# Multi-layer graph network: normalised neighbour sums, MLP, batch norm, residual output

A Trainium2 kernel in raw Bass, and a series of changes to it. Each change is traced through the code, then its result is given.

The first Block splits node indices into low and high codes, builds a degree histogram on the Tensor engine from one-hot tiles, and derives degree factors and an edge table; `countsT` and `hT` hold many short-lived views at this stage. A second Block works on edge windows, with a path for irregular inputs selected by `flag_row`. The last Block runs the layers: the Tensor engine transposes node features, sums neighbours through `countsT` and applies the MLP in seven column chunks, while the Vector engine scales the sums and gathers batch-norm statistics and the Scalar engine normalises. Inside a Block, ordering between engines and DMAs is written by hand with counting semaphores. Chains of dependent Vector instructions are ordered by `link` and `chain`, which signal and wait after each instruction.

## The inputs

The reference program's inputs, by name, type and shape:

~~~text
x: float32 [3125, 256]
src: int32 [53125]
dst: int32 [53125]
edge_attr_4: float32 [53125, 4]
L0_gnn_mlp_w: float32 [5, 512, 256]
L0_gnn_mlp_b: float32 [5, 256]
L0_gnn_ew1: float32 [5, 1, 128]
L0_gnn_ew2: float32 [5, 3, 128]
L0_gnn_bn_g: float32 [5, 256]
L0_gnn_bn_b: float32 [5, 256]
~~~

## The kernel

This version passes the check below. Parts that the changes do not touch are left out, as marked.

~~~python
import concourse.bass as bass
from concourse import mybir
from contextlib import ExitStack
def gnn_program(nc, x, src, dst, edge_attr, mlp_w, mlp_b, ew1, ew2, bn_g, bn_b, out):
    f32, f16, i32 = mybir.dt.float32, mybir.dt.float16, mybir.dt.int32
    ALU, ACT, AX = mybir.AluOpType, mybir.ActivationFunctionType, mybir.AxisListType
    P = 128
    N, D = x.shape
    E = src.shape[0]
    K_ATTR = edge_attr.shape[1]
    L = mlp_w.shape[0]
    HALVES = D // P
    BLOCKS = -(-N // P)
    TAIL = N - (BLOCKS - 1) * P
    LO, HI = 64, 49
    NP = LO * HI
    WIN = 16
    NW = NP // WIN
    WQ = LO // WIN
    WKEYS = BLOCKS * WIN
    WT = 3
    CAP = WT * P
    UN = 4
    CH = 448
    NCH = NP // CH
    LAST_CH = N - (NCH - 1) * CH
    EPP = 420
    EP = P * EPP
    ROWS = E // EPP
    REST = E - ROWS * EPP
    PAD_DST = 4000
    GRP = 2
    HALF = EP // GRP
    LC = 480
    LSTEPS = HALF // LC
    HCH = 70
    HSTEPS = EPP // HCH
    TW = 8
    DSCALE = 1024.0
    HSCALE = 256.0
    EPS = 1e-5
    BQ = 5
    NBQ = BLOCKS // BQ
# ... lines 44 to 47 left out
    with ctx:
        ctx.enter_context(nc.allow_non_contiguous_dma(reason="short tables, once"))
        def sb(name, shape, dt):
            return ctx.enter_context(nc.sbuf_tensor(name, shape, dt))
        def sem(name):
            return ctx.enter_context(nc.semaphore(name))
        edge_table = nc.dram_tensor("edge_table", [EP, TW], f32).ap()
        src_lo_dram = nc.dram_tensor("src_lo_dram", [EP], f16).ap()
        src_hi_dram = nc.dram_tensor("src_hi_dram", [EP], f16).ap()
        src_factor_dram = nc.dram_tensor("src_factor_dram", [EP], f32).ap()
        dst_factor_dram = nc.dram_tensor("dst_factor_dram", [NP], f32).ap()
        starts_dram = nc.dram_tensor("starts_dram", [NW], i32).ap()
        countsT = sb("countsT", [P, BLOCKS * NP], f16)
        hT = sb("hT", [P, HALVES * NP], f32)
        hs = sb("hs", [P, BLOCKS * 2 * D], f16)
        work = sb("work", [P, 2816], f32)
# ... lines 64 to 72 left out
        flag_row = sb("flag_row", [1, 1], i32)
        edge_buf = sb("edge_buf", [P, UN, WT, TW], f32)
        dcol = sb("dcol", [P, BLOCKS], f32)
        ewt = sb("ewt", [P, D], f32)
        aff = sb("aff", [P, 3, L * HALVES], f32)
        stats = sb("stats", [P, HALVES * NCH * 6], f32)
        small = sb("small", [P, 24], f32)
        mv = sb("mv", [P, 4 * BLOCKS], f32)
        mv_a = sb("mv_a", [P, 2 * BLOCKS], f32)
        def early(lo, n, dt=f16):
            view = countsT[:, lo:lo + n]
            return view if dt == f16 else view.bitcast(dt)
        lo_bc = early(0, HALF)
        hi_bc = early(HALF, HALF)
        at = GRP * HALF
        oh_lo = early(at, 2 * HCH * LO).rearrange("p (b t v) -> p b t v", b=2, v=LO)
        oh_hi = early(at + 2 * HCH * LO, 2 * HCH * HI).rearrange("p (b t v) -> p b t v", b=2, v=HI)
        factor_rows = early(at, 2 * 2 * 4 * LC, f32).rearrange("p (b n) -> p b n", b=2)
        picked = early(at + 16 * LC, 2 * 2 * LC, f32).rearrange("p (b n) -> p b n", b=2)
        table_at = at + 2 * HCH * (LO + HI)
        table_tile = early(table_at, 2 * EPP * TW, f32).rearrange("p (e w) -> p e w", w=TW)
        assert 20 * LC <= 2 * HCH * (LO + HI) and table_at + 2 * EPP * TW <= BLOCKS * NP
        hs_f = hs[:, :].bitcast(f32)
        src_f = hs_f[:, 0:EPP]
        dst_f = hs_f[:, EPP:2 * EPP]
        src_i = hs_f[:, 2 * EPP:3 * EPP].bitcast(i32)
        dst_i = hs_f[:, 3 * EPP:4 * EPP].bitcast(i32)
        tmp_i = hs_f[:, 4 * EPP:5 * EPP].bitcast(i32)
        next_i = hs_f[:, 5 * EPP:6 * EPP].bitcast(i32)
        attr16 = hs_f[:, 6 * EPP:10 * EPP].bitcast(f16).rearrange("p (e k) -> p e k", k=2 * K_ATTR)
        all_dst = hs_f[:, 10 * EPP:10 * EPP + NP // 2].bitcast(f16)
        all_src = hs_f[:, 10 * EPP + NP // 2:10 * EPP + NP // 2 + P // 2].bitcast(f16)
        x_tiles = hs_f[:, 0:BLOCKS * D].rearrange("p (i f) -> p i f", i=BLOCKS)
        attr = hT[:, 0:EPP * K_ATTR].rearrange("p (e k) -> p e k", k=K_ATTR)
        q = EPP * K_ATTR
        src_factor = hT[:, q:q + EPP]
        src_lo = hT[:, q + EPP:q + EPP + EPP // 2].bitcast(f16)
        src_hi = hT[:, q + EPP + EPP // 2:q + 2 * EPP].bitcast(f16)
        dst_lo = hT[:, q + 2 * EPP:q + 2 * EPP + EPP // 2].bitcast(f16)
        dst_hi = hT[:, q + 2 * EPP + EPP // 2:q + 3 * EPP].bitcast(f16)
# ... lines 113 to 121 left out
        group_of = hT[:, q2 + 512:q2 + 514]
        lanes = hT[:, q2 + 514:q2 + 515]
        lane_lo = hT[:, q2 + 515:q2 + 516]
        lane_hi = hT[:, q2 + 516:q2 + 517]
        steps5 = hT[:, q2 + 520:q2 + 525]
# ... lines 127 to 132 left out
        dblk = hT[:, q2 + 600:q2 + 600 + P].bitcast(f16).rearrange("p (s c) -> p s c", s=2)
        assert q2 + 600 + P <= HALVES * NP
        attr_sums = hT[0:K_ATTR, 0:NP]
        attr_parts = hT[0:K_ATTR, NP:2 * NP].bitcast(f16).rearrange("p (s n) -> p s n", s=2)
        work16 = work[:, :].bitcast(f16)
        oh_key = work16[:, 0:2 * WT * WKEYS].rearrange("p (b k v) -> p b k v", b=2, k=WT)
# ... lines 139 to 145 left out
        banks = [ctx.enter_context(nc.psum_tensor(f"bank{n}", [P, 512], f32)) for n in range(8)]
        s_pads, s_src, s_dst, s_next, s_attr = (sem(n) for n in ("s_pads", "s_src", "s_dst", "s_next", "s_attr"))
        s_iota, s_ident0, s_ident = sem("s_iota"), sem("s_ident0"), sem("s_ident")
        s_dve1, s_codes, s_codes_out, s_bc = sem("s_dve1"), sem("s_codes"), sem("s_codes_out"), sem("s_bc")
        s_hist_oh, s_hist_mm, s_hist, s_deg, s_rep = (sem(n) for n in ("s_hist_oh", "s_hist_mm", "s_hist", "s_deg", "s_rep"))
# ... lines 151 to 153 left out
        s_rowf, s_rowf_out = sem("s_rowf"), sem("s_rowf_out")
        s_match, s_look, s_picked, s_reduced, s_rows = (sem(n) for n in ("s_match", "s_look", "s_picked", "s_reduced", "s_rows"))
        s_rows_out = [sem("s_rows_out0"), sem("s_rows_out1")]
        s_factor, s_table, s_table_out, s_z = sem("s_factor"), sem("s_table"), sem("s_table_out"), sem("s_z")
        def edges_in(eng, tile, flat, count, signal):
            full, rest = count // EPP, count % EPP
            eng.dma_start(tile[0:full], flat[0:full * EPP].rearrange("(p e) -> p e", e=EPP)).then_inc(signal, 16)
            eng.dma_start(tile[full:full + 1, 0:rest], flat[full * EPP:count].unsqueeze(0)).then_inc(signal, 16)
        with nc.Block() as block:
            @block.gpsimd
            def _(pool):
                nc.gpsimd.memset(dst_i, PAD_DST)
                nc.gpsimd.memset(src_i, 0)
                nc.gpsimd.memset(next_i, PAD_DST)
                nc.gpsimd.memset(attr, 0.0).then_inc(s_pads, 1)
                nc.gpsimd.iota(iota_row[:, :], [[1, CH]], base=0, channel_multiplier=0,
                               allow_small_or_imprecise_dtypes=True)
                nc.gpsimd.iota(lanes, [[0, 1]], base=0, channel_multiplier=1, allow_small_or_imprecise_dtypes=True)
                nc.gpsimd.iota(steps5, [[WIN, 5]], base=0, channel_multiplier=0, allow_small_or_imprecise_dtypes=True)
                nc.gpsimd.iota(win_node[:, :], [[WIN, NW]], base=0, channel_multiplier=0,
                               allow_small_or_imprecise_dtypes=True)
                nc.gpsimd.iota(win_key[:, :], [[WKEYS, NW]], base=0, channel_multiplier=0,
                               allow_small_or_imprecise_dtypes=True).then_inc(s_iota, 1)
                nc.gpsimd.memset(zeros16[:, :], 0.0)
                nc.gpsimd.memset(ident[:, :], 0.0).then_inc(s_ident0, 1)
                pool.wait_ge(s_ident0, 1)
                nc.gpsimd.affine_select(out=ident[:, :], in_=ident[:, :], compare_op=ALU.not_equal, fill=1.0,
                                        base=0, pattern=[[-1, P]], channel_multiplier=1).then_inc(s_ident, 1)
            @block.sync
            def _(sp):
                sp.wait_ge(s_pads, 1)
                edges_in(sp, dst_i, dst, E, s_dst)
                edges_in(sp, src_i, src, E, s_src)
                edges_in(sp, next_i, dst[1:E], E - 1, s_next)
                sp.dma_start(attr[0:ROWS], edge_attr[0:ROWS * EPP, :].rearrange("(p e) k -> p e k", e=EPP)
                             ).then_inc(s_attr, 16)
                sp.dma_start(attr[ROWS:ROWS + 1, 0:REST], edge_attr[ROWS * EPP:E, :].unsqueeze(0)).then_inc(s_attr, 16)
# ... lines 191 to 193 left out
                sp.wait_ge(s_codes_out, 32)
                for g in range(GRP):
                    sp.dma_start(lo_bc[g * LO:(g + 1) * LO],
                                 src_lo_dram[g * HALF:(g + 1) * HALF].partition_broadcast(LO)).then_inc(s_bc, 16)
# ... lines 198 to 205 left out
                with sp.Fori(0, LSTEPS // 8) as k:
                    for b in range(2):
                        sp.wait_ge(s_rows, k * 8 + 4 * b + 4)
                        sp.dma_start(src_factor_dram.rearrange("(g s n) -> g s n", g=GRP, n=4 * LC)
                                     [:, bass.ds(2 * k + b, 1), :].rearrange("g s n -> g (s n)"),
                                     factor_rows[0:GRP, b, :]).then_inc(s_rows_out[b], 16)
                for b in range(2):
                    sp.wait_ge(s_rows_out[b], 16 * (LSTEPS // 8))
                sp.dma_start(src_factor, src_factor_dram.rearrange("(p e) -> p e", e=EPP)).then_inc(s_factor, 16)
                sp.wait_ge(s_table, 1)
                sp.dma_start(edge_table.rearrange("(p e) w -> p (e w)", e=EPP),
                             table_tile.rearrange("p e w -> p (e w)")).then_inc(s_table_out, 16)
                sp.wait_ge(s_starts_in, 16)
                sp.wait_ge(s_rowf_out, 16)
                sp.wait_ge(s_table_out, 16)
            @block.vector
            def _(dve):
                steps = [0]
                def link(ins):
                    steps[0] += 1
                    ins.then_inc(s_dve1, 1)
                    dve.wait_ge(s_dve1, steps[0])
# ... lines 228 to 233 left out
                link(nc.vector.tensor_copy(dst_lo, tmp_i))
                link(nc.vector.tensor_scalar(tmp_i, dst_i, 6, None, ALU.logical_shift_right))
                link(nc.vector.tensor_copy(dst_hi, tmp_i))
                def hist(t0, b):
                    nc.vector.tensor_tensor(
                        oh_lo[:, b], iota_row[:, 0:LO].unsqueeze(1).broadcast_to([P, HCH, LO]),
                        dst_lo[:, bass.ds(t0, HCH)].unsqueeze(2).broadcast_to([P, HCH, LO]), ALU.is_equal)
                    nc.vector.tensor_tensor(
                        oh_hi[:, b], iota_row[:, 0:HI].unsqueeze(1).broadcast_to([P, HCH, HI]),
                        dst_hi[:, bass.ds(t0, HCH)].unsqueeze(2).broadcast_to([P, HCH, HI]), ALU.is_equal
                    ).then_inc(s_hist_oh, 1)
                for b in range(2):
                    hist(b * HCH, b)
                with dve.Fori(1, HSTEPS // 2) as k:
                    for b in range(2):
                        dve.wait_ge(s_hist_mm, 2 * k + b - 1)
                        hist((2 * k + b) * HCH, b)
                dve.wait_ge(s_src, 32)
                link(nc.vector.tensor_copy(src_f, src_i))
                link(nc.vector.tensor_scalar(tmp_i, src_i, LO - 1, None, ALU.bitwise_and))
                link(nc.vector.tensor_copy(src_lo, tmp_i))
                link(nc.vector.tensor_scalar(tmp_i, src_i, 6, None, ALU.logical_shift_right))
                nc.vector.tensor_copy(src_hi, tmp_i).then_inc(s_codes, 1)
                dve.wait_ge(s_codes, 1)
                link(nc.vector.tensor_scalar(tmp_i, src_i, P - 1, None, ALU.bitwise_and))
                link(nc.vector.tensor_copy(table_tile[:, :, 1], tmp_i))
                link(nc.vector.tensor_scalar(tmp_i, src_i, 7, None, ALU.logical_shift_right))
                link(nc.vector.scalar_tensor_tensor(table_tile[:, :, 0], dst_f, float(BLOCKS), tmp_i, ALU.mult, ALU.add))
                link(nc.vector.tensor_copy(table_tile[:, :, 2], dst_f))
                dve.wait_ge(s_next, 32)
                link(nc.vector.tensor_tensor(disorder, dst_i, next_i, ALU.is_gt))
                link(nc.vector.reduce_sum(bad, disorder, AX.X))
                nc.vector.memset(ones_t, 1.0)
                nc.vector.memset(ones1, 1.0)
                nc.vector.memset(dblk, 0.0)
                nc.vector.memset(dcol[:, :], 0.0)
                link(nc.vector.tensor_scalar(group_of[:, 1:2], lanes, float(HI), None, ALU.is_ge))
                nc.vector.tensor_scalar(group_of[:, 0:1], group_of[:, 1:2], -1.0, 1.0, ALU.mult, ALU.add)
                link(nc.vector.scalar_tensor_tensor(lane_hi, group_of[:, 1:2], -float(HI), lanes, ALU.mult, ALU.add))
                link(nc.vector.tensor_scalar(lane_lo, lanes, float(LO), None, ALU.is_ge))
                link(nc.vector.scalar_tensor_tensor(lane_lo, lane_lo, -float(LO), lanes, ALU.mult, ALU.add))
                link(nc.vector.tensor_scalar(below[0:LO], steps5[0:LO], lane_lo[0:LO], None, ALU.is_gt))
                link(nc.vector.tensor_tensor(within[0:LO], below[0:LO, 1:5], below[0:LO, 0:4], ALU.subtract))
                dve.wait_ge(s_ident, 1)
                nc.vector.tensor_copy(twice[0:LO, 0:LO], ident[0:LO, 0:LO])
                link(nc.vector.tensor_copy(twice[0:LO, LO:P], ident[0:LO, 0:LO]))
                dve.wait_ge(s_hist, 1)
                nc.vector.tensor_copy(t3[0:LO], banks[0][0:LO, 0:HI]).then_inc(s_deg, 1)
                dve.wait_ge(s_rep, 1)
                link(nc.vector.tensor_copy(deg, banks[1][:, 0:HI]))
                link(nc.vector.tensor_tensor_scan(t1[0:WQ], ones_t[0:WQ], banks[2][0:WQ, 0:HI], 0.0, ALU.mult, ALU.add))
                link(nc.vector.tensor_tensor(t1[0:WQ], t1[0:WQ], banks[2][0:WQ, 0:HI], ALU.subtract))
                link(nc.vector.tensor_tensor(t1[0:WQ], t1[0:WQ], banks[3][0:WQ, 0:HI], ALU.add))
                nc.vector.tensor_copy(starts_i[0:WQ], t1[0:WQ]).then_inc(s_starts, 1)
                link(nc.vector.tensor_scalar(t2[0:WQ], banks[4][0:WQ, 0:HI], float(CAP), None, ALU.is_gt))
                link(nc.vector.reduce_sum(bad4[0:WQ], t2[0:WQ], AX.X))
                link(nc.vector.tensor_tensor(bad[0:WQ], bad[0:WQ], bad4[0:WQ], ALU.add))
                nc.vector.tensor_copy(bad, bad).then_inc(s_bad, 1)
                nc.vector.tensor_scalar(t1, deg, 1.0, None, ALU.max).then_inc(s_clamped, 1)
                dve.wait_ge(s_clamped, 1)
                dve.wait_ge(s_sqrt, 1)
                link(nc.vector.reciprocal(dinv, t2))
                link(nc.vector.tensor_tensor(t3, dinv, dinv, ALU.mult))
                link(nc.vector.tensor_tensor(t3, t3, t1, ALU.mult))
                link(nc.vector.tensor_scalar(t3, t3, -0.5, 1.5, ALU.mult, ALU.add))
                link(nc.vector.tensor_tensor(dinv, dinv, t3, ALU.mult))
                link(nc.vector.tensor_scalar(t3, deg, 0.0, None, ALU.is_gt))
                link(nc.vector.tensor_tensor(dinv, dinv, t3, ALU.mult))
                nc.vector.tensor_scalar(t3, dinv, 1.0 / HSCALE, None, ALU.mult).then_inc(s_rowf, 1)
                nc.vector.tensor_scalar(dcol[0:LO, 0:BLOCKS], dinv[0:LO, 0:HI:2], HSCALE, None, ALU.mult)
                nc.vector.tensor_scalar(dcol[LO:P, 0:BLOCKS - 1], dinv[LO:P, 1:HI:2], HSCALE, None, ALU.mult)
                link(nc.vector.tensor_scalar(t1, dinv, DSCALE, None, ALU.mult))
                for g in range(GRP):
                    r = slice(g * LO, (g + 1) * LO)
                    link(nc.vector.tensor_copy(dblk[r, 0, g * HI:(g + 1) * HI], t1[r]))
# ... lines 309 to 312 left out
                nc.vector.tensor_copy(flag_row[:, :], banks[5][0:1, 0:1])
                dve.wait_ge(s_bc, 16 * 2 * GRP)
                with dve.Fori(0, 7) as k:
                    part = lo_bc[:, bass.ds(k * (HALF // 7), HALF // 7)]
                    nc.vector.tensor_scalar(part, part, lane_lo, None, ALU.is_equal).then_inc(s_match, 1)
                with dve.Fori(0, LSTEPS // 8) as k:
                    for j in range(8):
# ... lines 320 to 322 left out
                        nc.vector.scalar_tensor_tensor(
                            picked[0:GRP * HI, j % 2], hi_bc[0:GRP * HI, bass.ds(n * LC, LC)], lane_hi[0:GRP * HI],
                            banks[j % 2][0:GRP * HI, 0:LC], ALU.is_equal, ALU.mult).then_inc(s_picked, 1)
                dve.wait_ge(s_attr, 32)
                dve.wait_ge(s_factor, 16)
                link(nc.vector.tensor_tensor(attr, attr, src_factor.unsqueeze(2).broadcast_to([P, EPP, K_ATTR]), ALU.mult))
                link(nc.vector.tensor_copy(attr16[:, :, 0:K_ATTR], attr))
                link(nc.vector.tensor_tensor(attr16[:, :, K_ATTR:2 * K_ATTR], attr, attr16[:, :, 0:K_ATTR], ALU.subtract))
                nc.vector.tensor_copy(table_tile[:, :, 4:8], attr16.bitcast(f32)).then_inc(s_table, 1)
            @block.scalar
            def _(act):
                act.wait_ge(s_clamped, 1)
                nc.scalar.activation(t2, t1, ACT.Sqrt).then_inc(s_sqrt, 1)
                def rows(k, first):
                    for j in range(8):
                        if j % 4 == 0 and not first:
                            act.wait_ge(s_rows_out[j // 4], k * 16)
                        act.wait_ge(s_reduced, k * 8 + j + 3)
                        nc.scalar.copy(factor_rows[0:GRP, j // 4, (j % 4) * LC:(j % 4 + 1) * LC],
                                       banks[2 + j % 2][0:GRP, 0:LC]).then_inc(s_rows, 1)
                rows(0, True)
                with act.Fori(1, LSTEPS // 8) as k:
                    rows(k, False)
            @block.tensor
            def _(pe):
                pe.wait_ge(s_ident, 1)
                nc.tensor.matmul(banks[0][0:LO, 0:HI], zeros16[:, 0:LO], zeros16[:, 0:HI], start=True, stop=False)
                with pe.Fori(0, HSTEPS // 2) as k:
# ... lines 351 to 356 left out
                nc.tensor.matmul(banks[0][0:LO, 0:HI], zeros16[:, 0:LO], zeros16[:, 0:HI], start=False,
                                 stop=True).then_inc(s_hist, 1)
                pe.wait_ge(s_deg, 1)
                nc.tensor.matmul(banks[1][:, 0:HI], twice[0:LO, :], t3[0:LO], start=True, stop=True)
                nc.tensor.matmul(banks[2][0:WQ, 0:HI], below[0:LO, 4:5].broadcast_to([LO, WQ]), t3[0:LO], start=True, stop=True)
                nc.tensor.matmul(banks[3][0:WQ, 0:HI], below[0:LO, 0:WQ], t3[0:LO], start=True, stop=True)
                nc.tensor.matmul(banks[4][0:WQ, 0:HI], within[0:LO], t3[0:LO], start=True, stop=True).then_inc(s_rep, 1)
                pe.wait_ge(s_bad, 1)
                nc.tensor.matmul(banks[5][0:1, 0:1], bad, ones1, start=True, stop=True).then_inc(s_badsum, 1)
                pe.wait_ge(s_dblk, 1)
                pe.wait_ge(s_match, 7)
                pe.sem_inc(s_reduced, 2)
                def look(n, j):
                    if j >= 2:
                        pe.wait_ge(s_picked, n - 1)
                    for s in range(2):
                        last = nc.tensor.matmul(banks[j % 2][0:GRP * HI, 0:LC], dblk[:, s, 0:GRP * HI],
                                                lo_bc[:, bass.ds(n * LC, LC)], start=(s == 0), stop=(s == 1))
                    last.then_inc(s_look, 1)
                with pe.Fori(0, LSTEPS // 8) as k:
                    look(k * 8, 0)
                    for j in range(8):
# ... lines 379 to 383 left out
                        nc.tensor.matmul(banks[2 + j % 2][0:GRP, 0:LC], group_of[0:GRP * HI], picked[0:GRP * HI, j % 2],
                                         start=True, stop=True).then_inc(s_reduced, 1)
                    pe.wait_ge(s_rows, k * 8 + 8)
        s_edges = [sem(f"s_edges{j}") for j in range(UN)]
# ... lines 388 to 390 left out
        with nc.Block() as block:
# ... lines 392 to 397 left out
                    def fetch(k, first):
                        for j in range(UN):
                            w = UN * k + j
                            start = sp.value_load(starts_row[0:1, bass.ds(w, 1)], min_val=0, max_val=E)
                            if not first:
                                sp.wait_ge(s_window, w - UN + 1)
                            sp.dma_start(edge_buf[:, j].rearrange("p k w -> p (k w)"),
                                         edge_table[bass.ds(start, CAP), :].rearrange("(p k) w -> p (k w)", k=WT)
                                         ).then_inc(s_edges[j], 16)
# ... lines 407 to 418 left out
                    def all_edges(first, t, node0):
                        dve.wait_ge(s_all_mm, first)
                        for c in range(NCH):
                            last = nc.vector.tensor_scalar(all_dst[:, c * CH:(c + 1) * CH], iota_row[:, :], float(c * CH),
                                                           dst_f[:, bass.ds(t, 1)], ALU.add, ALU.is_equal)
                        if node0 is not None:
                            last = nc.vector.tensor_scalar(all_src, iota_row[:, 0:P], node0,
                                                           src_f[:, bass.ds(t, 1)], ALU.add, ALU.is_equal)
                        last.then_inc(s_all_oh, 1)
# ... lines 428 to 457 left out
            def _(pe):
                irregular = pe.value_load(flag_row[0:1, 0:1])
                with pe.If(irregular > 0):
                    def all_edges(base, lhsT, rows):
                        for c in range(NCH):
                            nc.tensor.matmul(banks[c][0:rows, 0:CH], zeros16[:, 0:rows], zeros16[:, :], start=True, stop=False)
                        with pe.Fori(0, EPP) as t:
                            pe.wait_ge(s_all_oh, base + t + 1)
                            parts = lhsT(t)
                            for w in parts:
# ... lines 468 to 541 left out
        EWR = slice(LO, LO + 2 * K_ATTR)
        x_again = countsT[:, 0:2 * BLOCKS * D].bitcast(f32).rearrange("p (i f) -> p i f", i=BLOCKS)
        out_tiles = countsT[:, 2 * BLOCKS * D:4 * BLOCKS * D].bitcast(f32).rearrange("p (i f) -> p i f", i=BLOCKS)
        def nodes(i):
            return P if i < BLOCKS - 1 else TAIL
        with nc.Block() as block:
            @block.sync
            def _(sp):
                sp.dma_start(x_tiles[:, 0:BLOCKS - 1], x[0:(BLOCKS - 1) * P, :].rearrange("(i p) f -> p i f", p=P)).then_inc(s_x, 16)
                sp.dma_start(x_tiles[0:TAIL, BLOCKS - 1], x[(BLOCKS - 1) * P:N, :]).then_inc(s_x, 16)
                for n, v in enumerate((mlp_b, bn_g, bn_b)):
                    sp.dma_start(aff[:, n, :], v.rearrange("l (f p) -> p (l f)", p=P)).then_inc(s_aff, 16)
                sp.wait_ge(s_lnz, 1)
                def layer(l):
                    sp.wait_ge(s_mlp, l * NCH + 1)
                    sp.dma_start(weights, mlp_w[bass.ds(l, 1)].rearrange("l (k p) n -> p (l k) n", p=P)).then_inc(s_w, 16)
                    sp.wait_ge(s_ewparts, l + 1)
                    for s in range(2):
                        r = LO + K_ATTR * s
                        sp.dma_start(ewt[r:r + 3, P:D], ew2[bass.ds(l, 1)].rearrange("l k n -> (l k) n")).then_inc(s_ew, 16)
                        sp.dma_start(ewt[r + 3:r + 4, 0:P], ew1[bass.ds(l, 1)].rearrange("l k n -> (l k) n")).then_inc(s_ew, 16)
                    with sp.Fori(0, NCH) as c:
                        sp.wait_ge(s_agg[1], l * NCH + c + 1)
                        sp.dma_start(dst_factor, dst_factor_dram[bass.ds(c * CH, CH)].partition_broadcast(P)).then_inc(s_df, 16)
# ... lines 566 to 580 left out
            def _(pool):
                nc.gpsimd.memset(ewt[:, :], 0.0).then_inc(s_ewparts, 1)
            @block.vector
            def _(dve):
                steps = [0]
                def link(ins):
                    steps[0] += 1
                    ins.then_inc(s_chain, 1)
                    dve.wait_ge(s_chain, steps[0])
                def newton(v, r, t, chain):
                    chain(nc.vector.reciprocal(r, r))
                    chain(nc.vector.tensor_tensor(t, r, r, ALU.mult))
                    chain(nc.vector.tensor_tensor(t, t, v, ALU.mult))
                    chain(nc.vector.tensor_scalar(t, t, -0.5, 1.5, ALU.mult, ALU.add))
                    chain(nc.vector.tensor_tensor(r, r, t, ALU.mult))
# ... lines 596 to 603 left out
                dve.sem_inc(s_lnz, 1)
                nc.vector.tensor_scalar(ln_v, mean_var[:, :, 1], EPS, None, ALU.add).then_inc(s_var, 1)
                dve.wait_ge(s_var, 1)
                dve.wait_ge(s_root, 1)
                newton(ln_v, ln_r, ln_t, link)
                nc.vector.scalar_tensor_tensor(ln_b, mean_var[:, :, 0], -1.0, ln_r, ALU.mult, ALU.mult).then_inc(s_ln, 1)
                nc.vector.memset(hT3[:, :, N:NP], 0.0)
                for i in range(BLOCKS):
# ... lines 612 to 618 left out
                for h in range(2):
                    dve.sem_inc(s_agg[h], 1)
                base = steps[0]
                CHAIN = 11
                def layer(l):
                    dve.wait_ge(s_ewhi, l + 1)
                    nc.vector.scalar_tensor_tensor(hs4[EWR, BLOCKS - 1, 1], ewt[EWR, :], HSCALE, hs4[EWR, BLOCKS - 1, 0],
                                                   ALU.mult, ALU.subtract).then_inc(s_ewparts, 1)
                    for i in range(BLOCKS):
                        dve.wait_ge(s_hi, l * BLOCKS + i + 1)
                        n = nodes(i)
                        nc.vector.scalar_tensor_tensor(hs4[0:n, i, 1], banks[4 + i % 2][0:n, 0:D], dcol[0:n, i:i + 1],
                                                       hs4[0:n, i, 0], ALU.mult, ALU.subtract).then_inc(s_parts, 1)
                    def take(n, h):
                        dve.wait_ge(s_sum[h], n + 1)
                        dve.wait_ge(s_mlp, n + 1)
                        if h == 0:
                            dve.wait_ge(s_df, 16 * n + 16)
                        nc.vector.tensor_tensor(agg[:, h, :], banks[h][:, 0:CH], dst_factor, ALU.mult).then_inc(s_agg[h], 1)
                    def chunk_stats(n, c, size):
                        dve.wait_ge(s_relu, n + 2)
                        for f in range(HALVES):
                            last = nc.vector.bn_stats(stats4[:, f, c, :] if isinstance(c, int) else
                                                      stats4[:, f, bass.ds(c, 1), :].rearrange("p c s -> p (c s)"),
                                                      hT3[:, f, bass.ds(c * CH, size)])
                        return last
                    take(l * NCH, 0)
                    take(l * NCH, 1)
                    with dve.Fori(1, NCH) as c:
                        take(l * NCH + c, 0)
                        chunk_stats(l * NCH + c - 1, c - 1, CH)
                        take(l * NCH + c, 1)
                    count = [0]
                    def chain(ins):
                        count[0] += 1
                        ins.then_inc(s_chain, 1)
                        dve.wait_ge(s_chain, l * CHAIN + base + count[0])
                    chain(chunk_stats(l * NCH + NCH - 1, NCH - 1, LAST_CH))
                    nc.vector.memset(bn_shift, 0.0)
                    for f in range(HALVES):
                        last = nc.vector.bn_aggr(bn_mv[:, f], stats4[:, f].rearrange("p c s -> p (c s)"))
                    chain(last)
                    chain(nc.vector.tensor_scalar(bn_v, bn_mv[:, :, 1], EPS, None, ALU.add))
                    nc.vector.tensor_copy(bn_t, bn_v).then_inc(s_bnvar, 1)
                    dve.wait_ge(s_bnroot, l + 1)
                    newton(bn_v, bn_r, bn_t, chain)
                    cols = bass.ds(l * HALVES, HALVES)
                    chain(nc.vector.tensor_tensor(bn_scale, bn_r, aff[:, 1, cols], ALU.mult))
                    chain(nc.vector.tensor_tensor(bn_t, bn_mv[:, :, 0], bn_scale, ALU.mult))
                    chain(nc.vector.tensor_tensor(bn_shift, aff[:, 2, cols], bn_t, ALU.subtract))
                    assert count[0] == CHAIN, count
                    dve.sem_inc(s_affine, 1)
                dve.wait_ge(s_aff, 48)
                with dve.Fori(0, L - 1) as l:
                    layer(l)
                layer(L - 1)
                dve.wait_ge(s_xr, 32)
                for i in range(BLOCKS):
                    n = nodes(i)
                    dve.wait_ge(s_tr, L * BLOCKS + i + 1)
                    nc.vector.tensor_tensor(out_tiles[0:n, i], banks[4 + i % 2][0:n, 0:D], x_again[0:n, i], ALU.add).then_inc(s_res, 1)
            @block.scalar
            def _(act):
# ... lines 682 to 707 left out
                def normalize(func):
                    for g in range(NBQ):
                        cols = slice(g * BQ * P, min((g + 1) * BQ * P, NP))
                        for f in range(HALVES):
                            last = nc.scalar.activation(hT3[:, f, cols], hT3[:, f, cols], func, bias=bn_shift[:, f:f + 1],
                                                        scale=bn_scale[:, f:f + 1])
                        last.then_inc(s_norm, 1)
                act.wait_ge(s_aff, 48)
                with act.Fori(0, L - 1) as l:
                    layer(l)
                    normalize(ACT.Relu)
                layer(L - 1)
                normalize(ACT.Identity)
            @block.tensor
            def _(pe):
                for i in range(BLOCKS):
                    n = nodes(i)
                    pe.wait_ge(s_h, i + 1)
                    if i >= 2:
                        pe.wait_ge(s_h0, i - 1)
                    for f in range(HALVES):
                        last = nc.tensor.transpose(banks[4 + i % 2][:, f * P:f * P + n], x_tiles[0:n, i, f * P:(f + 1) * P],
                                                   ident[0:n, 0:n])
                    last.then_inc(s_h0T, 1)
                pe.sem_inc(s_mlp, 1)
                def transposes(l, ready):
                    for i in range(BLOCKS):
                        n = nodes(i)
                        if i % BQ == 0:
                            pe.wait_ge(s_norm, l * NBQ + i // BQ + 1)
                        if 2 <= i < BLOCKS - 1:
                            pe.wait_ge(ready, (l * BLOCKS if ready is s_parts else 0) + i - 1 + (i == BLOCKS - 2))
                        for f in range(HALVES):
                            last = nc.tensor.transpose(banks[4 + i % 2][0:n, f * P:(f + 1) * P],
                                                       hT3[:, f, i * P:i * P + n], ident[:, :])
                        last.then_inc(s_tr, 1)
                def layer(l):
                    transposes(l, s_parts)
                    pe.wait_ge(s_parts, l * BLOCKS + BLOCKS)
                    pe.wait_ge(s_ewparts, l + 2)
                    def sums(n, c, h):
                        pe.wait_ge(s_agg[h], n + 1)
                        for i in range(BLOCKS):
                            for s in range(2):
                                last = nc.tensor.matmul(banks[h][:, 0:CH], hs4[:, i, s, h * P:(h + 1) * P],
                                                        countsT[:, bass.ds(c * CH + i * NP, CH)],
                                                        start=(i == 0 and s == 0), stop=(i == BLOCKS - 1 and s == 1))
                        last.then_inc(s_sum[h], 1)
                    def mlp(n, c):
                        pe.wait_ge(s_w, 16 * l + 16)
                        for h in range(2):
                            pe.wait_ge(s_agg[h], n + 2)
                        pe.wait_ge(s_relu, n + 1)
                        for f in range(HALVES):
                            for k in range(4):
                                rhs = hT3[:, k, bass.ds(c * CH, CH)] if k < 2 else agg[:, k - 2, :]
                                last = nc.tensor.matmul(banks[2 + f][:, 0:CH], weights[:, k, f * P:(f + 1) * P], rhs,
                                                        start=(k == 0), stop=(k == 3))
                        last.then_inc(s_mlp, 1)
                    sums(l * NCH, 0, 0)
                    sums(l * NCH, 0, 1)
                    with pe.Fori(1, NCH) as c:
                        sums(l * NCH + c, c, 0)
                        mlp(l * NCH + c - 1, c - 1)
                        sums(l * NCH + c, c, 1)
                    mlp(l * NCH + NCH - 1, NCH - 1)
                with pe.Fori(0, L - 1) as l:
                    layer(l)
                layer(L - 1)
                transposes(L, s_res)
_INS = ["x", "src", "dst", "edge_attr_4", "L0_gnn_mlp_w", "L0_gnn_mlp_b", "L0_gnn_ew1", "L0_gnn_ew2", "L0_gnn_bn_g", "L0_gnn_bn_b"]
def kernel(**inputs):
# ... lines 780 to 785 left out
    for name in _INS:
        a = _np.ascontiguousarray(inputs[name])
        arrays[f"in_{name}"] = a
        args.append(nc.dram_tensor(f"in_{name}", a.shape, _mybir.dt.from_np(a.dtype), kind="ExternalInput").ap())
    shape = inputs["x"].shape
    args.append(nc.dram_tensor("out_0", shape, _mybir.dt.float32, kind="ExternalOutput").ap())
# ... lines 792 to 795 left out
~~~

## The check

Each version is built for the chip and then run in the instruction-level simulator with its race detector on. The run must end, and the outputs must be finite and agree with the reference within bounds. A version can fail by a data race (a PSUM bank conflict among them), a semaphore race, a deadlock, NaN or inf, wrong values, a read of memory that it has not written, or a refusal by the build. The simulator fills memory that was never written with NaN and refuses most reads of bytes that still belong to an earlier tile.

## Change 1, to the kernel above

~~~diff
--- before.py
+++ after.py
@@ -754,7 +754,6 @@
                                                         start=(i == 0 and s == 0), stop=(i == BLOCKS - 1 and s == 1))
                         last.then_inc(s_sum[h], 1)
                     def mlp(n, c):
-                        pe.wait_ge(s_w, 16 * l + 16)
                         for h in range(2):
                             pe.wait_ge(s_agg[h], n + 2)
                         pe.wait_ge(s_relu, n + 1)
~~~

The change removes the Tensor engine's wait on `s_w` at the head of `mlp`, and leaves the load of `weights` and its increment in place. Two things are to be checked: whether the remaining waits on `s_agg` and `s_relu` establish that layer `l`'s `weights` have landed before `mlp` reads them, and whether the `s_mlp` wait keeps each reload behind the previous layer's last read of `weights`.

`mlp(n, c)` still waits for `s_agg[0]` at `n + 2`. One count is the initial `dve.sem_inc(s_agg[h], 1)`, so `take(n, 0)` has run, and that waited for `s_df` at `16 * n + 16`. The Sync engine issues that `dst_factor` load behind layer `l`'s load of `weights`, on one queue. Issue order alone proves nothing. Both loads, however, have 128 as their slowest dimension on both sides, so each uses all 16 DMA engines. The Trainium skill, "DMA: Bandwidth & Descriptors", states that an engine's semaphore increment lands only after every earlier write of that engine. The `s_agg[1]` wait keeps two `dst_factor` loads from being in flight together, so the count means all 16 engines have posted. Their shares of `weights` have then landed.

`s_mlp` gets one increment from `pe.sem_inc(s_mlp, 1)` and one per `mlp`, with `NCH` = 3136 / 448 = 7 per layer. `sp.wait_ge(s_mlp, l * NCH + 1)` needs all 7·`l` earlier ones. Each sits on its `mlp`'s last matmul, and matmuls complete in order, so the reload follows every earlier read.

Verdict: it passes the check.

Result: the version passed the check.

## Change 2, to the kernel above

~~~diff
--- before.py
+++ after.py
@@ -735,8 +735,9 @@
                         n = nodes(i)
                         if i % BQ == 0:
                             pe.wait_ge(s_norm, l * NBQ + i // BQ + 1)
-                        if 2 <= i < BLOCKS - 1:
-                            pe.wait_ge(ready, (l * BLOCKS if ready is s_parts else 0) + i - 1 + (i == BLOCKS - 2))
+                        if i >= 2:
+                            pe.wait_ge(ready, (l * BLOCKS if ready is s_parts else 0) + i - 1)
+                        pe.wait_ge(s_ident, 1)
                         for f in range(HALVES):
                             last = nc.tensor.transpose(banks[4 + i % 2][0:n, f * P:(f + 1) * P],
                                                        hT3[:, f, i * P:i * P + n], ident[:, :])
~~~

The change makes `transposes` wait on `ready` for every block from the third on, each with the count `i - 1`, and adds a wait on `s_ident` for every block. Two things are to be checked: whether that count means `banks[4 + i % 2]` has been read for block `i - 2`, the last two blocks included, and whether `s_ident` still stands at 1 or more in this later `Block`.

`dinv[LO:P, 1:HI:2]` has 24 columns for `BLOCKS - 1`, so there are 25 blocks. In the Vector loop of `layer`, block j waits for `s_hi`, reads `banks[4 + j % 2]` and raises `s_parts` once. The Vector queue is strict FIFO and these increments fire on completion, as the Trainium skill's "PSUM — Partial Sum Buffer" states. A count of `l * BLOCKS + i - 1` therefore means blocks 0 to `i - 2` have been read. Block 23 waits through block 21 and block 24 through block 22, the earlier users of their banks. With `s_res` the base is 0 and each residual addition adds one. From the second call of `transposes` on, blocks 0 and 1 follow the previous layer's `pe.wait_ge(s_parts, l * BLOCKS + BLOCKS)`; in the first call the change leaves their order as it was. The kernel above asked for 23 increments before block 23 already, so asking for 22 there and 23 at block 24 cannot close a circle.

`s_ident` is raised by the `affine_select` and entered in `ctx`, which spans all the Blocks. `wait_ge` only compares: the Vector and Tensor engines both wait on that single increment in the first Block. The new wait returns at once.

Verdict: it passes the check.

Result: the version passed the check.

## Change 3, to the kernel above

~~~diff
--- before.py
+++ after.py
@@ -89,9 +89,8 @@
         oh_hi = early(at + 2 * HCH * LO, 2 * HCH * HI).rearrange("p (b t v) -> p b t v", b=2, v=HI)
         factor_rows = early(at, 2 * 2 * 4 * LC, f32).rearrange("p (b n) -> p b n", b=2)
         picked = early(at + 16 * LC, 2 * 2 * LC, f32).rearrange("p (b n) -> p b n", b=2)
-        table_at = at + 2 * HCH * (LO + HI)
-        table_tile = early(table_at, 2 * EPP * TW, f32).rearrange("p (e w) -> p e w", w=TW)
-        assert 20 * LC <= 2 * HCH * (LO + HI) and table_at + 2 * EPP * TW <= BLOCKS * NP
+        table_tile = early(at + 20 * LC, 2 * EPP * TW, f32).rearrange("p (e w) -> p e w", w=TW)
+        assert at + 20 * LC + 2 * EPP * TW <= BLOCKS * NP
         hs_f = hs[:, :].bitcast(f32)
         src_f = hs_f[:, 0:EPP]
         dst_f = hs_f[:, EPP:2 * EPP]
~~~

The change starts `table_tile` at `at + 20 * LC`, directly behind `picked`, instead of behind `oh_hi`, and adjusts the assertion. Two things are to be checked: whether `factor_rows` and `picked` end at or before the new start of `table_tile`, and whether the Tensor engine has finished its histogram reads of any `oh_hi` bytes that `table_tile` covers before the Vector engine writes its columns.

`at` is `GRP * HALF` = 53760. `factor_rows` takes 7680 fp16 elements from there, to 61440, and `picked` takes 1920 more, to 63360. The new start, `at + 20 * LC`, is also 63360, so these two views end exactly where `table_tile` begins.

`oh_lo` holds 53760 to 62720 and `oh_hi` holds 62720 to 69580, with 3430 elements per buffer. `table_tile` now covers 63360 to 70080, so it lies over most of `oh_hi[:, 0]` and all of `oh_hi[:, 1]`. `HSTEPS` is 6. The Vector loop's last wait, at `k` = 2 and `b` = 1, is for `s_hist_mm` at 4, which covers batches 0 to 3. Batches 4 and 5 go into the two buffers with no later wait on `s_hist_mm`.

After the loop the Vector engine waits for `s_src` and for its own `s_dve1` and `s_codes`, then runs `tensor_copy(table_tile[:, :, 1], tmp_i)`. `dve.wait_ge(s_hist, 1)` comes only further down. The copy can overwrite every eighth fp32 slot while the Tensor engine still reads batch 4 from `oh_hi[:, 0]`, which corrupts the degree histogram.

Verdict: it fails with a data race.

Result: the version failed with a data race.

~~~text
RaceCondition: Single-core race (core 0)
WRITE(countsT) without proper synchronization with prior op READ(countsT) which is PE instruction #295, but this WRITE is only synchronized with PE instructions through #281.
Prior Instruction I-525 :  PE Matmult out=[dt.float32@bank0_set:[[512, 64], [1, 49]]] in=[dt.float16@countsT_set+63357:[[78400, 128], [1, 49]], dt.float16@countsT_set+54592:[[78400, 128], [1, 64]]] start_tensor_calc=False stop_tensor_calc=False tile_size=(128, 64) tile_position=(0, 0) 
Current Instruction I-210 : DVE TensorCopy wait:S[s_dve1]>=11 out=[dt.float32@countsT_set+31681:[[39200, 128], [8, 420]]] in=[dt.int32@hs_set+1680:[[6400, 128], [1, 420]]]  update:S[s_dve1]++1
~~~

## Change 4, to the kernel above

~~~diff
--- before.py
+++ after.py
@@ -654,7 +654,6 @@
                         ins.then_inc(s_chain, 1)
                         dve.wait_ge(s_chain, l * CHAIN + base + count[0])
                     chain(chunk_stats(l * NCH + NCH - 1, NCH - 1, LAST_CH))
-                    nc.vector.memset(bn_shift, 0.0)
                     for f in range(HALVES):
                         last = nc.vector.bn_aggr(bn_mv[:, f], stats4[:, f].rearrange("p c s -> p (c s)"))
                     chain(last)
~~~

The change removes the `memset` that sets `bn_shift` to zero in each layer before `bn_aggr`. Two things are to be checked: whether every read of `bn_shift`, by `normalize` or any other instruction, comes after the subtraction that writes all of it in that layer, and whether the `chain` counts on `s_chain` still order `chunk_stats`, `bn_aggr` and the instructions behind them.

Behind the removed line the Vector engine runs `bn_aggr`, the `EPS` addition, a copy, `newton` and the products for `bn_scale` and `bn_t`. None of these has `bn_shift` as an operand. The next instruction to touch it is `tensor_tensor(bn_shift, aff[:, 2, cols], bn_t, ALU.subtract)`, which writes all `HALVES` columns that `normalize` takes as `bias`. It sits in `chain`, so `dve.sem_inc(s_affine, 1)` runs after it has completed; the zeros were always replaced before that signal. The kernel above is free of races, so semaphores order the Scalar reads against this subtraction. The `memset` had no `then_inc`, and the diff alters no wait. `bn_scale`, read by the same activation, comes from the same chain with no `memset` at all.

The `memset` was not passed to `chain`. The links are one for `chunk_stats`, one for `bn_aggr`, one for `EPS`, five in `newton` and three at the end: 11, equal to `CHAIN`. The wait behind `chunk_stats` for `l * CHAIN + base + 1` still stands directly before `bn_aggr`, and each later link waits for its own count.

Verdict: it passes the check.

Result: the version passed the check.
